# A change to a kernel

A Trainium2 kernel in raw Bass. Each change is traced through the code before it is run; then its result is given, and at the end why.

## The kernel

This version passes the check below. Parts that the changes do not touch are left out, as marked.

~~~python
from contextlib import ExitStack
import concourse.bass as bass
from concourse import mybir
F32 = mybir.dt.float32
I32 = mybir.dt.int32
U32 = mybir.dt.uint32
ALU = mybir.AluOpType
ACT = mybir.ActivationFunctionType
AX_X = mybir.AxisListType.X
P = 128
TILES = 8
SLOTS = 4
LAG = 2
WIN = 128
CHUNK = 256
PAD_DST = 8192
EPS = 1e-5
def gnn_kernel(nc, x, src, dst, w1, b1, gamma, beta, w2, b2, wl, bl, out):
    N, D = x.shape
    E = src.shape[0]
    HID = w1.shape[1]
    DH, HT = D // P, HID // P
    GE = TILES * P
    NG = -(-E // GE)
    TAIL = E - (NG - 1) * GE
    NWIN = -(-N // WIN)
    NCOL = max(N, NWIN * WIN) + WIN
    NB = -(-N // P)
    NCH = N // CHUNK
    REM = N - NCH * CHUNK
    BPC = CHUNK // P
    NP = NG // (2 * SLOTS)
    REST = 2 * (NP - LAG)
    assert NG % (2 * SLOTS) == 0 and NG <= P and NCH % 2 == 0 and 0 < REM <= P and D == 2 * P and HT % 2 == 0
    assert NCH - REST == 2
    assert N < PAD_DST - WIN
    x1_d = nc.dram_tensor("x1_d", (N, D), F32).ap()
    tables = [nc.dram_tensor(f"table{i}_d", (N, D), F32).ap() for i in range(2)]
    h_d = nc.dram_tensor("h_d", ((NCH + 1) * P, HT * CHUNK), F32).ap()
    with ExitStack() as ctx:
        def sb(name, shape, dt=F32):
            return ctx.enter_context(nc.sbuf_tensor(name, shape, dt))
        def sem(name):
            return ctx.enter_context(nc.semaphore(name))
        banks = [ctx.enter_context(nc.psum_tensor(f"bank{i}", [P, 512], F32)) for i in range(8)]
        iota = sb("iota", [P, P])
        iota1 = sb("iota1", [P, P])
        iotap = sb("iotap", [P, 1])
        ident = sb("ident", [P, P])
        before = sb("before", [NG, NG])
        ones = sb("ones", [P, 1])
# ... lines 52 to 58 stand in the diff
        bias_bc = sb("bias_bc", [P, 4, D])
        idx = sb("idx", [P, NG, TILES], I32)
        rel = sb("rel", [P, NG + 1, TILES])
        dst1 = sb("dst1", [P, NG, TILES])
        ctl = sb("ctl", [1, NG, 4], I32)
        early = sb("early", [1, 1], I32)
        least = sb("least", [1, NG])
        late = sb("late", [1, 3, NG])
        acc = sb("acc", [P, DH, NCOL])
        degrow = sb("degrow", [1, NCOL])
        ring = sb("ring", [P, SLOTS, TILES, D])
# ... lines 70 to 75 stand in the diff
        degroot = sb("degroot", [P, NB])
        dinv = sb("dinv", [P, NB])
        stats = sb("stats", [P, HT, NCH + 1, 6])
        bnmv = sb("bnmv", [P, HT, 2])
        bntmp = sb("bntmp", [P, 3, HT])
        bnscale = sb("bnscale", [P, HT])
        bnbias = sb("bnbias", [P, HT])
        xs = sb("xs", [P, 2, BPC, D])
        x1s = sb("x1s", [P, 2, BPC, D])
        ts = sb("ts", [P, 2, BPC, D])
        hs = sb("hs", [P, 2, HT, CHUNK])
        us = sb("us", [P, 2, DH, CHUNK])
        yt = sb("yt", [P, BPC, D])
        lnst = sb("lnst", [P, BPC, 6])
# ... lines 90 to 105 stand in the diff
        s_ptr = sem("s_ptr")
        s_idx = sem("s_idx")
        s_wtp = sem("s_wtp")
        s_wtc = sem("s_wtc")
        s_xl = [sem(f"s_xl{i}") for i in range(2)]
        s_xt = sem("s_xt")
        s_own = sem("s_own")
        s_h = sem("s_h")
        s_stats = sem("s_stats")
        s_hs = sem("s_hs")
        s_hst = [sem(f"s_hst{i}") for i in range(2)]
        s_hl = [sem(f"s_hl{i}") for i in range(2)]
        s_degl = sem("s_degl")
        s_degt = sem("s_degt")
        s_deg = sem("s_deg")
        s_rt = sem("s_rt")
        s_apart = sem("s_apart")
        aggs = [{
            "idxbuf": sem(f"s_idxbuf{a}"),
            "rows": [sem(f"s_rows{a}_{q}") for q in range(SLOTS)],
            "hot": sem(f"s_hot{a}"),
            "sum": sem(f"s_sum{a}"),
            "acc": sem(f"s_acc{a}"),
            "hotx": sem(f"s_hotx{a}"), "sumx": sem(f"s_sumx{a}"), "accx": sem(f"s_accx{a}"),
        } for a in range(4)]
        dense = [{
            "chunk": sem(f"s_chunk{a}"),
            "relu": sem(f"s_relu{a}"),
            "y": sem(f"s_y{a}"),
            "v": sem(f"s_v{a}"),
            "std": sem(f"s_std{a}"),
            "xl": [sem(f"s_dxl{a}_{i}") for i in range(2)],
            "st": [sem(f"s_st{a}_{i}") for i in range(2)],
            "tt": sem(f"s_tt{a}"),
            "self": sem(f"s_self{a}"),
        } for a in range(4)]
        STEPS = [7, 2, 2, 6]
        ADDED, NORMED = 2, 4
        HP = HT // 2
        SUM0, ACC0 = SLOTS, 2
        block = ctx.enter_context(nc.Block())
        def wait(eng, s, n):
            if not isinstance(n, int) or n > 0:
                eng.wait_ge(s, n)
        def wait_apart(eng, s, n):
            wait(eng, s, n)
            if not isinstance(n, int):
                eng.sem_inc(s_apart)
        def order(eng, s):
            n = [0]
            def step(ins):
                n[0] += 1
                ins.then_inc(s, 1)
                eng.wait_ge(s, n[0])
            return step
# ... lines 161 to 174 stand in the diff
                for u in range(2):
                    retire(u, u, 0, both * (LAG + 1) - behind)
            with eng.Fori(LAG + 1, NP) as i:
                for u in range(2):
                    some(i, range(u * SLOTS, (u + 1) * SLOTS))
                    with if_early(eng, True):
                        retire(i * 2 + (u - 2 * LAG), u, i - LAG, i * both + ((u + 1) * SLOTS - behind))
            with if_early(eng, False):
                for u in range(2):
                    retire(u, u, 0, NG)
                with eng.Fori(1, REST // 2) as i:
                    for u in range(2):
                        retire(i * 2 + u, u, i, NG)
            rest()
        LAST = [(NCH - 2, 0, CHUNK, NCH // 2 - 1), (NCH - 1, 1, CHUNK, NCH // 2 - 1), (NCH, 0, REM, NCH // 2)]
        def chunks(eng, body):
            for u in range(2):
                body(u, u, CHUNK, 0)
            with eng.Fori(1, NCH // 2) as i:
# ... lines 194 to 199 stand in the diff
            return [(b, min(P, n - b * P)) for b in range(-(-n // P))]
        def rows_of(t, c, n):
            v = t[bass.ds(c * CHUNK, n), :]
            return v.rearrange("(b p) d -> p b d", p=P) if n == CHUNK else v
        def tile_of(buf, u, n):
            return buf[:, u, :, :] if n == CHUNK else buf[0:n, u, 0, :]
        def halves(bank, n):
            return bank[:, :].rearrange("p (h n) -> p h n", h=DH)[:, :, 0:n]
        def hidden_at(c):
            return h_d[bass.ds(c * P, P), :]
        def stored(eng, a, per):
            eng.wait_ge(dense[a]["st"][0], 16 * per * (NCH // 2 + 1))
            eng.wait_ge(dense[a]["st"][1], 16 * per * (NCH // 2))
# ... lines 213 to 225 stand in the diff
                sp.dma_start(bias_bc[:, i, :], v.rearrange("(a n) -> a n", a=1).to_broadcast([P, D])).then_inc(s_wts, 16)
            def store_hidden(c, u):
                sp.wait_ge(s_hs, c * HP + HP)
                sp.dma_start(hidden_at(c), hs[:, u, :, :].rearrange("p m n -> p (m n)")).then_inc(s_hst[u], 16)
# ... lines 230 to 239 stand in the diff
            sp.dma_start(deg[0:NB - 1, :], degrow[0:1, 0:full]).then_inc(s_degl, 16)
# ... lines 241 to 260 stand in the diff
            dense_io(3, x1_d, ((x1s, out),))
            stored(sp, 3, 1)
        @block.gpsimd
        def _(pool):
            first = TAIL // P * P
            pool.memset(src_i[:, first:GE], 0)
            pool.memset(dst_i[:, first:GE], PAD_DST).then_inc(s_const, 1)
            pool.memset(degrow[:, :], 0.0)
            pool.memset(deg[:, :], 0.0)
            for t, base, step, cm in ((iota, 0, 1, 0), (iota1, 1, 1, 0), (iotap, 0, 0, 1)):
                pool.iota(t[:, :], pattern=[[step, t.shape[1]]], base=base, channel_multiplier=cm,
                          allow_small_or_imprecise_dtypes=True)
            pool.iota(least[:, :], pattern=[[CHUNK, NG // SLOTS], [0, SLOTS]], base=(1 - 2 * LAG) * CHUNK,
                      channel_multiplier=0, allow_small_or_imprecise_dtypes=True)
            pool.memset(rel[:, NG, :], float(PAD_DST))
            pool.memset(ones[:, :], 1.0)
            pool.memset(eps[:, :], EPS).then_inc(s_const, 1)
            def gather(a, table):
                g = aggs[a]
                with pool.Fori(0, NG // SLOTS) as i:
                    for q in range(SLOTS):
                        k = i * SLOTS + q
                        pool.wait_ge(g["sum"], SUM0 + k + 1 - SLOTS)
                        wait_apart(pool, g["idxbuf"], k + 1)
                        for j in range(TILES):
                            at = bass.IndirectOffsetOnAxis(ap=idxbuf[:, q, j:j + 1].bitcast(U32), axis=0)
# ... lines 287 to 298 stand in the diff
            gather(2, tables[1])
            stored(pool, 2, 1)
# ... lines 301 to 314 stand in the diff
                wait(act, s_hst[u], i * 16)
                for pr in range(HP):
                    act.wait_ge(s_stats, c * HP + pr + 1)
                    act.copy(hs[:, u, 2 * pr:2 * pr + 2, 0:n],
                             banks[pr % 2][:, :].rearrange("p (e n) -> p e n", e=2)[:, :, 0:n]).then_inc(s_hs, 1)
            def take(a, c, u, n, need):
                d = dense[a]
                wait(act, d["y"], c - 1)
                wait_apart(act, aggs[a]["acc"], ACC0 + need)
                act.copy(us[:, u, :, 0:n], acc[:, :, cols(c, n)]).then_inc(d["chunk"], 1)
            def finish(a, c, u, n, i):
# ... lines 326 to 335 stand in the diff
                    act.copy(idxbuf[:, q, :], idx[:, k, :]).then_inc(g["idxbuf"], 1)
                def retire(c, u, i, need):
                    if a > 0:
                        take(a, c, u, CHUNK, need)
                    if not isinstance(c, int) or c > 0:
                        finish(a, c - 1, 1 - u, CHUNK, i if u else i - 1)
                def rest():
                    if a > 0:
                        take(a, *LAST[0][0:3], NG)
                    finish(a, REST - 1, 1, CHUNK, REST // 2 - 1)
                    if a > 0:
                        take(a, *LAST[1][0:3], NG)
                    finish(a, *LAST[0])
                    if a > 0:
# ... lines 350 to 390 stand in the diff
                    if j % 4 == 3:
                        ins.then_inc(s_ptr, 1)
            pe.matmul(banks[6][0:1, 0:NG], gcol[:, 0:1], ident[0:NG, 0:NG], start=True, stop=True)
            pe.matmul(banks[6][0:1, P:P + NG], gcol[:, 3:4], ident[0:NG, 0:NG], start=True, stop=True)
            pe.matmul(banks[6][0:1, 2 * P:2 * P + NG], gcol[:, 3:4], before[:, :], start=True, stop=True).then_inc(s_ptr, 1)
            pe.wait_ge(s_idx, 8)
            pe.wait_ge(s_wts, 16 * 12)
            for l in range(3):
# ... lines 399 to 413 stand in the diff
                                        start=(j == 0), stop=(j == TILES - 1))
                ins.then_inc(signal, 1)
            def transpose(buf, bank, u, n):
                for b, rows in blocks(n):
                    for h in range(DH):
                        at = h * CHUNK + b * P
                        ins = pe.transpose(bank[:, at:at + rows], buf[0:rows, u, b, h * P:(h + 1) * P],
                                           ident[0:rows, 0:rows])
                return ins
            def hidden(c, u, n, i):
                pe.wait_ge(s_xl[u], i * 16 + 16)
                transpose(xs, banks[2 + u], u, n).then_inc(s_xt, 1)
                pe.wait_ge(s_own, c + 1)
                for pr in range(HP):
                    wait(pe, s_hs, c * HP + pr - 1)
                    for e in range(2):
                        m = 2 * pr + e
                        for h in range(DH):
                            ins = pe.matmul(banks[pr % 2][:, e * CHUNK:e * CHUNK + n], w1_s[:, h, m * P:(m + 1) * P],
                                            acc[:, h, cols(c, n)], start=(h == 0), stop=(h == DH - 1))
                    ins.then_inc(s_h, 1)
            def transpose_rows(a, c, u, n):
                d = dense[a]
                pe.wait_ge(d["v"], c * STEPS[a] + STEPS[a])
                wait(pe, d["self"], c - 1 if a > 0 else c)
                transpose(ts, banks[u], u, n).then_inc(d["tt"], 1)
            def layer(a, c, u, n):
                d = dense[a]
                pe.wait_ge(d["chunk"], c + 1)
                wait(pe, d["v"], (c - 2) * STEPS[a] + 1)
                for b, rows in blocks(n):
                    for h in range(DH):
                        ins = pe.matmul(banks[2 + u][0:rows, b * D:(b + 1) * D], us[:, u, h, b * P:b * P + rows],
                                        wt_s[:, a - 1, h, :], start=(h == 0), stop=(h == DH - 1))
                ins.then_inc(d["y"], 1)
            def aggregate(a):
                g = aggs[a]
# ... lines 451 to 465 stand in the diff
                    else:
                        layer(a, c, u, CHUNK)
                        if a < 3:
                            transpose_rows(a, c, u, CHUNK)
                def rest():
                    if a == 0:
                        for chunk in LAST:
                            hidden(*chunk)
                        return
                    layer(a, *LAST[0][0:3])
                    layer(a, *LAST[1][0:3])
                    if a < 3:
                        transpose_rows(a, *LAST[0][0:3])
                    layer(a, *LAST[2][0:3])
                    if a < 3:
                        transpose_rows(a, *LAST[1][0:3])
                        transpose_rows(a, *LAST[2][0:3])
                passes(pe, group, retire, rest)
# ... lines 484 to 514 stand in the diff
            step(dve.tensor_reduce(gcol[:, 1:2], mask_f, AX_X, ALU.max))
            dve.tensor_scalar(rel_f, dst_f, gcol[:, 0:1], None, ALU.subtract)
# ... lines 517 to 527 stand in the diff
            dve.tensor_tensor(late[:, 0, :], least[:, :], banks[6][0:1, 0:NG], ALU.is_gt)
            dve.drain()
            dve.tensor_tensor(late[:, 1, :], late[:, 0, :], banks[6][0:1, P:P + NG], ALU.add)
            dve.drain()
            dve.tensor_reduce(late[:, 2, 0:1], late[:, 1, :], AX_X, ALU.max)
# ... lines 533 to 541 stand in the diff
                    dve.tensor_tensor(to, to, bank[0:1, DH * WIN:DH * WIN + WIN], ALU.add)
                to = acc[:, :, bass.ds(start, WIN)]
                return dve.tensor_tensor(to, to, bank[:, 0:DH * WIN].rearrange("p (h n) -> p h n", h=DH), ALU.add)
            def hidden(c, u, n, i, done):
                dve.wait_ge(s_xt, c + 1)
                dve.wait_ge(aggs[0]["acc"], ACC0 + done)
                to = acc[:, :, cols(c, n)]
                dve.tensor_tensor(to, to, halves(banks[2 + u], n), ALU.add).then_inc(s_own, 1)
                for pr in range(HP):
                    dve.wait_ge(s_h, c * HP + pr + 1)
                    for e in range(2):
                        ins = dve.bn_stats(stats[:, 2 * pr + e, c, :], banks[pr % 2][:, e * CHUNK:e * CHUNK + n])
                    ins.then_inc(s_stats, 1)
            def aggregate(a):
                g = aggs[a]
# ... lines 557 to 563 stand in the diff
                    hot_of(k + 1, (q + 1) % 2)
                    wait_apart(dve, g["acc"], ACC0 + k)
                    with dve.If(wide > 0):
                        done = dve.value_load(ctl[0:1, k, 2:3], min_val=0, max_val=NWIN * NG)
                        dve.scalar_tensor_tensor(out=relx[:, 0, :], in0=rel[:, k, :], scalar=float(WIN),
                                                 in1=dst1[:, k, :], op0=ALU.is_ge, op1=ALU.mult)
                        dve.drain()
                        dve.tensor_scalar(relx[:, 1, :], relx[:, 0, :], float(WIN), None, ALU.add)
                        dve.drain()
# ... lines 573 to 579 stand in the diff
                    dve.wait_ge(g["sum"], SUM0 + k + 1)
                    add(a, start, banks[5 + q % 2]).then_inc(g["acc"], 1)
                def retire(c, u, i, done):
# ... lines 583 to 598 stand in the diff
                r = slice(0, rows)
                bank = banks[2 + u][r, 0:nb * D].rearrange("p (b d) -> p b d", d=D)
                y = yt[r, 0:nb, :]
                at = [0]
# ... lines 603 to 612 stand in the diff
                    step(*[dve.scalar_tensor_tensor(out=yt[r, b, :], in0=bank[:, b, :], scalar=scale(b),
# ... lines 614 to 620 stand in the diff
                dve.wait_ge(d["xl"][u], i * 16 + 16)
# ... lines 622 to 638 stand in the diff
            step(dve.tensor_scalar(degsum[:, :], banks[4][:, 0:NB], 1.0, None, ALU.add))
            dve.wait_ge(s_rt, 1)
            step(dve.reciprocal(dinv[:, :], degroot[:, :]))
            dve.wait_ge(s_stats, HP * (NCH + 1))
            for m in range(HT):
                ins = dve.bn_aggr(bnmv[:, m, :], stats[:, m, :, :].rearrange("p c s -> p (c s)"))
            step(ins)
            dve.wait_ge(s_wtc, 4)
            dve.wait_ge(s_rt, 2)
            b1_c, gamma_c, beta_c = (bncol[:, i * HT:(i + 1) * HT] for i in range(3))
            step(dve.reciprocal(bntmp[:, 1, :], bntmp[:, 0, :]))
            step(dve.tensor_tensor(bnscale[:, :], bntmp[:, 1, :], gamma_c, ALU.mult))
            step(dve.tensor_tensor(bntmp[:, 0, :], bnmv[:, :, 0], b1_c, ALU.add))
# ... lines 652 to 658 stand in the diff
_INS = ['x', 'src', 'dst', 'L0_gnn_W1', 'L0_gnn_b1', 'L0_gnn_gamma', 'L0_gnn_beta', 'L0_gnn_W2', 'L0_gnn_b2',
        'L1_gnn_W1', 'L1_gnn_b1', 'L1_gnn_W2', 'L1_gnn_b2', 'L1_gnn_W3', 'L1_gnn_b3']
def kernel(**inputs):
    import numpy as _np
    import concourse.bacc as _bacc
    from concourse import mybir as _mybir
    from concourse.bass_utils import run_bass_kernel_spmd as _run
    nc = _bacc.Bacc("TRN2", target_bir_lowering=False, num_devices=1)
# ... lines 667 to 672 left out
    gnn_kernel(nc, t["x"], t["src"], t["dst"], t["L0_gnn_W1"], t["L0_gnn_b1"], t["L0_gnn_gamma"], t["L0_gnn_beta"],
# ... lines 674 to 677 left out
~~~

## The check

Each version is built for the chip and then run in the instruction-level simulator with its race detector on. The run must end, and the outputs must be finite and agree with the reference within bounds. A version can fail by a data race, a semaphore race, a deadlock, NaN or inf, wrong values, a read of memory that it has not written, or a refusal by the build. The simulator fills memory that was never written with NaN and refuses most reads of bytes that still belong to an earlier tile. The race detector takes semaphore waits and drains, with what follows from them, as order. Queue order serves between TensorE's matmuls and transposes, except in the row-tile case below; on another engine it does not order a compute instruction's write after an earlier compute instruction's read, whatever the distance. It also counts as data races, when nothing orders them, two engines on one PSUM bank and 32-partition quadrant, reads included; two matmuls from different row tiles of one tiling mode into one bank and quadrant; and two Pool instructions in which different Q7 cores both read or both write the same 16 partitions, the cores being counted from each operand's start partition. A wait on an engine's compute instruction covers its earlier compute instructions. Most reads of SBUF or PSUM bytes last written under another tensor's name are refused, padding included.

## Change 1, to the kernel above

~~~diff
--- before.py
+++ after.py
@@ -52,7 +52,6 @@
         eps = sb("eps", [P, 1])
         w1_s = sb("w1_s", [P, DH, HID])
         w2_s = sb("w2_s", [P, HT, D])
-        wraw = sb("wraw", [P, 3, DH, D])
         wt_s = sb("wt_s", [P, 3, DH, D])
         bnrow = sb("bnrow", [3 * HT, P])
         bncol = sb("bncol", [P, 3 * HT])
@@ -70,6 +69,7 @@
         idxbuf = sb("idxbuf", [P, SLOTS, TILES], I32)
         hot = sb("hot", [P, 2, TILES, WIN])
         hotx = sb("hotx", [P, TILES, WIN])
+        hotsum = sb("hotsum", [P, 3, WIN])
         relx = sb("relx", [P, 2, TILES])
         deg = sb("deg", [NB, P])
         degsum = sb("degsum", [P, NB])
@@ -90,16 +90,17 @@
         lnmv = sb("lnmv", [P, BPC, 2])
         lnstd = sb("lnstd", [P, BPC])
         lnrec = sb("lnrec", [P, BPC])
-        flat = ring[:, :, :, :].rearrange("p s t d -> p (s t d)")
-        def stage(i):
-            return flat[0:NG, i * GE:(i + 1) * GE]
-        dst_i, src_i = stage(0).bitcast(I32), stage(1).bitcast(I32)
-        dst_f, src_f, rel_f, dst1_f = stage(2), stage(3), stage(4), stage(5)
-        mask_f = stage(6)
+        spare = hs[0:NG, :, :, :].rearrange("p b m n -> p (b m n)")
+        dst_i, src_i = spare[:, 0:GE].bitcast(I32), spare[:, GE:2 * GE].bitcast(I32)
+        dst_f, src_f = spare[:, 2 * GE:3 * GE], spare[:, 3 * GE:4 * GE]
+        rel_f, dst1_f = (t[0:NG, :, :, :].rearrange("p s b d -> p (s b d)") for t in (x1s, ts))
+        mask_f = us[0:NG, :, :, :].rearrange("p s h n -> p (s h n)")
         gcol = sb("gcol", [NG, 6])
-        hT = flat[:, 0:2 * HT * CHUNK].rearrange("p (b m n) -> p b m n", b=2, m=HT)
+        wraw = [hotx[:, i * 4:i * 4 + 4, :].rearrange("p t w -> p (t w)").rearrange("p (h d) -> p h d", h=DH)
+                for i in range(2)] + [yt[:, :, :]]
+        hT = ring[:, :, :, :].rearrange("p s t d -> p (s t d)")[:, 0:2 * HT * CHUNK].rearrange("p (b m n) -> p b m n", b=2, m=HT)
         s_const = sem("s_const")
-        s_edge = sem("s_edge")
+        s_edge = [sem(f"s_edge{i}") for i in range(2)]
         s_wts = sem("s_wts")
         s_setup = sem("s_setup")
         s_edgef = sem("s_edgef")
@@ -161,14 +162,17 @@
         def if_early(eng, want):
             flag = eng.value_load(early[0:1, 0:1], min_val=0, max_val=1)
             return eng.If(flag > 0) if want else eng.If(flag < 1)
-        def passes(eng, group, retire, rest, ahead=False):
+        def passes(eng, group, retire, rest, ahead=False, between=None):
             both = 2 * SLOTS
             behind = SLOTS if ahead else 0
             def some(i, gs):
                 for g in gs:
                     group(i * both + g, g % SLOTS, i * 2 + g // SLOTS)
             if ahead:
-                some(0, range(both))
+                some(0, range(SLOTS))
+                if between is not None:
+                    between()
+                some(0, range(SLOTS, both))
             with eng.Fori(1 if ahead else 0, LAG + 1) as i:
                 some(i, range(both))
             with if_early(eng, True):
@@ -194,6 +198,19 @@
                 for u in range(2):
                     body(i * 2 + u, u, CHUNK, i)
             body(NCH, 0, REM, NCH // 2)
+        def kept_first(eng, body):
+            body(0, NCH, 0, REM, 0)
+            body(1, NCH - 1, 1, CHUNK, 0)
+            for u in range(2):
+                body(2 + u, u, u, CHUNK, 1)
+            with eng.Fori(2, NCH // 2) as i:
+                for u in range(2):
+                    body(i * 2 + u, i * 2 + (u - 2), u, CHUNK, i)
+            body(NCH, NCH - 2, 0, CHUNK, NCH // 2)
+        def step_chunk(s):
+            if isinstance(s, int) and s < 2:
+                return (NCH, REM) if s == 0 else (NCH - 1, CHUNK)
+            return s - 2, CHUNK
         def cols(c, n):
             return bass.ds(c * CHUNK, n)
         def blocks(n):
@@ -213,13 +230,13 @@
         @block.sync
         def _(sp):
             sp.wait_ge(s_const, 1)
-            for t, e in ((dst_i, dst), (src_i, src)):
-                sp.dma_start(t[0:NG - 1, :], e[0:(NG - 1) * GE].rearrange("(g e) -> g e", e=GE)).then_inc(s_edge, 16)
-                sp.dma_start(t[NG - 1:NG, 0:TAIL], e[(NG - 1) * GE:E].rearrange("(a e) -> a e", a=1)).then_inc(s_edge, 16)
+            for t, e in ((src_i, src), (dst_i, dst)):
+                sp.dma_start(t[0:NG - 1, :], e[0:(NG - 1) * GE].rearrange("(g e) -> g e", e=GE)).then_inc(s_edge[t is dst_i], 16)
+                sp.dma_start(t[NG - 1:NG, 0:TAIL], e[(NG - 1) * GE:E].rearrange("(a e) -> a e", a=1)).then_inc(s_edge[t is dst_i], 16)
             sp.dma_start(w1_s[:, :, :], w1.rearrange("(h p) n -> p h n", p=P)).then_inc(s_wts, 16)
             sp.dma_start(w2_s[:, :, :], w2.rearrange("(m p) n -> p m n", p=P)).then_inc(s_wts, 16)
             for l in range(3):
-                sp.dma_start(wraw[:, l, :, :], wl[l].rearrange("(h p) n -> p h n", p=P)).then_inc(s_wts, 16)
+                sp.dma_start(wraw[l], wl[l].rearrange("(h p) n -> p h n", p=P)).then_inc(s_wts, 16)
             for i, v in enumerate((b1, gamma, beta)):
                 sp.dma_start(bnrow[i * HT:(i + 1) * HT, :], v.rearrange("(m p) -> m p", p=P)).then_inc(s_wts, 16)
             for i, v in enumerate((b2, *bl)):
@@ -230,10 +247,9 @@
             def hidden_io(c, u, n, i):
                 wait(sp, s_xt, c - 1)
                 sp.dma_start(tile_of(xs, u, n), rows_of(x, c, n)).then_inc(s_xl[u], 16)
-                if not isinstance(c, int) or c > 0:
+                if not isinstance(c, int) or 0 < c < NCH:
                     store_hidden(c - 1, 1 - u)
             chunks(sp, hidden_io)
-            store_hidden(NCH, 0)
             sp.wait_ge(aggs[0]["acc"], ACC0 + NG)
             sp.wait_ge(s_const, 2)
             full = (NB - 1) * P
@@ -241,20 +257,22 @@
             sp.dma_start(deg[NB - 1:NB, 0:N - full], degrow[0:1, full:N]).then_inc(s_degl, 16)
             def dense_io(a, source, stores):
                 d, K = dense[a], STEPS[a]
-                def load(c, u, n, i):
+                def body(s, c, u, n, i):
                     if source is not None:
-                        wait(sp, d["v"], (c - 2) * K + ADDED)
+                        wait(sp, d["v"], (s - 2) * K + ADDED)
                         sp.dma_start(tile_of(xs, u, n), rows_of(source, c, n)).then_inc(d["xl"][u], 16)
-                def store(c, u, n):
-                    sp.wait_ge(d["v"], c * K + K)
+                    if not isinstance(s, int) or s > 0:
+                        store(s - 1, 1 - u)
+                def store(s, u):
+                    c, n = step_chunk(s) if a == 0 else (s, REM if isinstance(s, int) and s == NCH else CHUNK)
+                    sp.wait_ge(d["v"], s * K + K)
                     for buf, t in stores:
                         sp.dma_start(rows_of(t, c, n), tile_of(buf, u, n)).then_inc(d["st"][u], 16)
-                def body(c, u, n, i):
-                    load(c, u, n, i)
-                    if not isinstance(c, int) or c > 0:
-                        store(c - 1, 1 - u, CHUNK)
-                chunks(sp, body)
-                store(NCH, 0, REM)
+                if a == 0:
+                    kept_first(sp, body)
+                else:
+                    chunks(sp, lambda c, u, n, i: body(c, c, u, n, i))
+                store(NCH, 0)
             dense_io(0, x, ((x1s, x1_d), (ts, tables[0])))
             dense_io(1, None, ((ts, tables[1]),))
             dense_io(2, None, ((ts, tables[0]),))
@@ -287,12 +305,13 @@
                             pool.indirect_dma_start(out=ring[:, q, j, :], out_offset=None, in_=table[:, :],
                                                     in_offset=at).then_inc(g["rows"][q], 16)
             gather(0, x)
-            pool.wait_ge(s_hst[0], 16 * (NCH // 2 + 1))
-            pool.wait_ge(s_hst[1], 16 * (NCH // 2))
-            def load_hidden(c, u, n, i):
-                wait(pool, dense[0]["relu"], c - 1)
-                pool.dma_start(hs[:, u, :, :].rearrange("p m n -> p (m n)"), hidden_at(c)).then_inc(s_hl[u], 16)
-            chunks(pool, load_hidden)
+            pool.wait_ge(s_hst[0], 16 * (NCH // 2))
+            pool.wait_ge(s_hst[1], 16 * (NCH // 2 - 1))
+            def load_hidden(s, c, u, n, i):
+                if not isinstance(s, int) or s > 1:
+                    pool.wait_ge(dense[0]["relu"], s - 1)
+                    pool.dma_start(hs[:, u, :, :].rearrange("p m n -> p (m n)"), hidden_at(c)).then_inc(s_hl[u], 16)
+            kept_first(pool, load_hidden)
             stored(pool, 0, 2)
             gather(1, tables[0])
             stored(pool, 1, 1)
@@ -301,14 +320,14 @@
             gather(3, tables[0])
         @block.scalar
         def _(act):
-            def own_term(a, c, u, n):
+            def own_term(a, s, c, u, n):
                 d = dense[a]
-                wait_apart(act, d["tt"], c + 1)
+                wait_apart(act, d["tt"], s + 1)
                 act.copy(acc[:, :, cols(c, n)], halves(banks[u], n)).then_inc(d["self"], 1)
-            def roots(a, c, n):
+            def roots(a, s, n):
                 d = dense[a]
                 rows, nb = min(n, P), len(blocks(n))
-                act.wait_ge(d["v"], c * STEPS[a] + NORMED)
+                act.wait_ge(d["v"], s * STEPS[a] + NORMED)
                 act.activation(lnstd[0:rows, 0:nb], lnmv[0:rows, 0:nb, 1], ACT.Sqrt,
                                bias=eps[0:rows, :]).then_inc(d["std"], 1)
             def keep_hidden(c, u, n, i):
@@ -326,10 +345,10 @@
                 if a == 0:
                     keep_hidden(c, u, n, i)
                 elif a < 3:
-                    own_term(a, c, u, n)
+                    own_term(a, c, c, u, n)
                 else:
                     roots(a, c, n)
-            def aggregate(a):
+            def aggregate(a, between=None):
                 g = aggs[a]
                 def group(k, q, i):
                     wait(act, g["rows"][q], i * (16 * TILES))
@@ -350,41 +369,44 @@
                         take(a, *LAST[2][0:3], NG)
                     finish(a, *LAST[1])
                     finish(a, *LAST[2])
-                passes(act, group, retire, rest, ahead=True)
-            act.wait_ge(s_idx, 8)
-            for l in range(3):
-                act.wait_ge(s_wtp, l + 1)
-                act.copy(wt_s[:, l, :, :], halves(banks[2 + l], D)).then_inc(s_wtc, 1)
-            act.wait_ge(s_wtp, 4)
-            act.copy(bncol[:, :], banks[7][:, 0:3 * HT]).then_inc(s_wtc, 1)
-            aggregate(0)
+                passes(act, group, retire, rest, ahead=True, between=between)
+            def weights():
+                for l in range(3):
+                    act.wait_ge(s_wtp, l + 1)
+                    act.copy(wt_s[:, l, :, :], halves(banks[2 + l], D)).then_inc(s_wtc, 1)
+                act.wait_ge(s_wtp, 4)
+                act.copy(bncol[:, :], banks[7][:, 0:3 * HT]).then_inc(s_wtc, 1)
+                act.wait_ge(s_idx, 8)
+            act.wait_ge(s_idx, 2)
+            aggregate(0, weights)
             act.wait_ge(s_deg, 1)
             act.activation(degroot[:, :], degsum[:, :], ACT.Sqrt).then_inc(s_rt, 1)
             act.wait_ge(s_deg, 3)
             act.activation(bntmp[:, 0, :], bnmv[:, :, 1], ACT.Sqrt, bias=eps[:, :]).then_inc(s_rt, 1)
             act.wait_ge(s_deg, 9)
-            def mlp(c, u, n, i):
+            def mlp(s, c, u, n, i):
                 d = dense[0]
-                act.wait_ge(s_hl[u], i * 16 + 16)
-                wait(act, d["y"], c - 1)
+                wait(act, s_hl[u], i * 16)
+                wait(act, d["y"], s - 1)
                 for m in range(HT):
                     ins = act.activation(hT[:, u, m, 0:n], hs[:, u, m, 0:n], ACT.Relu,
                                          scale=bnscale[:, m:m + 1], bias=bnbias[:, m:m + 1])
                 ins.then_inc(d["relu"], 1)
-                if not isinstance(c, int) or c > 1:
-                    own_term(0, c - 2, u, CHUNK)
-                if not isinstance(c, int) or c > 0:
-                    roots(0, c - 1, CHUNK)
-            chunks(act, mlp)
-            own_term(0, NCH - 1, 1, CHUNK)
-            roots(0, NCH, REM)
-            own_term(0, NCH, 0, REM)
+                if not isinstance(s, int) or s > 1:
+                    c2, n2 = step_chunk(s - 2)
+                    own_term(0, s - 2, c2, u, n2)
+                if not isinstance(s, int) or s > 0:
+                    roots(0, s - 1, step_chunk(s - 1)[1])
+            kept_first(act, mlp)
+            own_term(0, NCH - 1, NCH - 3, 1, CHUNK)
+            roots(0, NCH, CHUNK)
+            own_term(0, NCH, NCH - 2, 0, CHUNK)
             for a in range(1, 4):
                 aggregate(a)
         @block.tensor
         def _(pe):
-            pe.wait_ge(s_edgef, 1)
             for i, t in enumerate((src_f, rel_f, dst1_f)):
+                pe.wait_ge(s_edgef, 1 + (i > 0))
                 for j in range(TILES):
                     ins = pe.transpose(banks[2 * i + j // 4][:, (j % 4) * P:(j % 4) * P + NG],
                                        t[:, j * P:(j + 1) * P], ident[0:NG, 0:NG])
@@ -399,15 +421,13 @@
                 for ih in range(DH):
                     for oh in range(DH):
                         at = ih * D + oh * P
-                        ins = pe.transpose(banks[2 + l][:, at:at + P], wraw[:, l, oh, ih * P:(ih + 1) * P], ident[:, :])
+                        ins = pe.transpose(banks[2 + l][:, at:at + P], wraw[l][:, oh, ih * P:(ih + 1) * P], ident[:, :])
                 ins.then_inc(s_wtp, 1)
             pe.transpose(banks[7][:, 0:3 * HT], bnrow[:, :], ident[0:3 * HT, 0:3 * HT]).then_inc(s_wtp, 1)
             pe.wait_ge(s_wtc, 4)
-            def sums(a, bank, rows, hots, signal):
+            def sums(a, bank, rows, hots, total, signal):
                 if a == 0:
-                    for j in range(TILES):
-                        pe.matmul(bank[0:1, DH * WIN:DH * WIN + WIN], ones[:, :], hots[:, j, :],
-                                  start=(j == 0), stop=(j == TILES - 1))
+                    pe.matmul(bank[0:1, DH * WIN:DH * WIN + WIN], ones[:, :], total, start=True, stop=True)
                 for h in range(DH):
                     for j in range(TILES):
                         ins = pe.matmul(bank[:, h * WIN:(h + 1) * WIN], rows[:, j, h * P:(h + 1) * P], hots[:, j, :],
@@ -451,15 +471,16 @@
                 pe.sem_inc(g["sum"], SUM0)
                 def group(k, q, i):
                     wide = pe.value_load(ctl[0:1, k, 1:2], min_val=0, max_val=1)
-                    pe.wait_ge(g["hot"], k + 1)
+                    pe.wait_ge(g["hot"], (k + 1) * (2 if a == 0 else 1))
                     pe.wait_ge(g["rows"][q], i * (16 * TILES) + 16 * TILES)
                     with pe.If(wide > 0):
                         done = pe.value_load(ctl[0:1, k, 2:3], min_val=0, max_val=NWIN * NG)
                         with pe.Fori(0, NWIN) as w:
-                            pe.wait_ge(g["hotx"], done + w + 1)
-                            sums(a, banks[7], ring[:, q, :, :], hotx, g["sumx"])
+                            pe.wait_ge(g["hotx"], (done + w) * (2 if a == 0 else 1) + (2 if a == 0 else 1))
+                            sums(a, banks[7], ring[:, q, :, :], hotx, hotsum[:, 2, :], g["sumx"])
                     pe.wait_ge(g["acc"], ACC0 + k - 1)
-                    sums(a, banks[5 + q % 2], ring[:, q, :, :], hot[:, q % 2, :, :], g["sum"])
+                    sums(a, banks[5 + q % 2], ring[:, q, :, :], hot[:, q % 2, :, :],
+                         hotsum[:, q % 2, :], g["sum"])
                 def retire(c, u, i, done):
                     if a == 0:
                         hidden(c, u, CHUNK, i)
@@ -484,31 +505,37 @@
             aggregate(0)
             pe.wait_ge(s_degl, 32)
             pe.transpose(banks[4][:, 0:NB], deg[:, :], ident[0:NB, 0:NB]).then_inc(s_degt, 1)
-            def mlp(c, u, n, i):
+            def mlp(s, c, u, n, i):
                 d = dense[0]
-                pe.wait_ge(d["relu"], c + 1)
-                wait(pe, d["v"], (c - 2) * STEPS[0] + 1)
+                pe.wait_ge(d["relu"], s + 1)
+                wait(pe, d["v"], (s - 2) * STEPS[0] + 1)
                 for b, rows in blocks(n):
                     for m in range(HT):
                         ins = pe.matmul(banks[2 + u][0:rows, b * D:(b + 1) * D], hT[:, u, m, b * P:b * P + rows],
                                         w2_s[:, m, :], start=(m == 0), stop=(m == HT - 1))
-                    if b == 0:
-                        if not isinstance(c, int) or c > 0:
-                            transpose_rows(0, c - 1, 1 - u, CHUNK)
+                    if b == 0 and (not isinstance(s, int) or s > 0):
+                        transpose_rows(0, s - 1, 1 - u, step_chunk(s - 1)[1])
                 ins.then_inc(d["y"], 1)
-            chunks(pe, mlp)
-            transpose_rows(0, NCH, 0, REM)
+            kept_first(pe, mlp)
+            transpose_rows(0, NCH, 0, CHUNK)
             for a in range(1, 4):
                 aggregate(a)
         @block.vector
         def _(dve):
             step = order(dve, s_setup)
             dve.wait_ge(s_const, 2)
+            dve.tensor_scalar(ident[:, :], iota[:, :], iotap[:, :], None, ALU.is_equal)
             dve.tensor_scalar(before[:, :], iota[0:NG, 0:NG], iotap[0:NG, :], float(NWIN), ALU.is_gt, ALU.mult)
-            dve.tensor_scalar(ident[:, :], iota[:, :], iotap[:, :], None, ALU.is_equal)
-            dve.wait_ge(s_edge, 64)
-            dve.tensor_copy(src_f, src_i)
+            dve.wait_ge(s_edge[0], 32)
+            dve.tensor_copy(src_f, src_i).then_inc(s_edgef, 1)
+            dve.wait_ge(s_edge[1], 32)
             step(dve.tensor_copy(dst_f, dst_i))
+            def by_edge(n, t):
+                for e in range(2):
+                    dve.wait_ge(s_ptr, 2 * n + e + 1)
+                    dve.tensor_copy(t[:, 0:NG, 4 * e:4 * e + 4].rearrange("p g t -> p t g"),
+                                    banks[2 * n + e][:, :].rearrange("p (t g) -> p t g", g=P)[:, :, 0:NG]).then_inc(s_idx, 1)
+            by_edge(0, idx)
             dve.tensor_reduce(gcol[:, 0:1], dst_f, AX_X, ALU.min)
             step(dve.scalar_tensor_tensor(out=mask_f, in0=dst_f, scalar=float(PAD_DST), in1=dst_f, op0=ALU.is_lt,
                                           op1=ALU.mult))
@@ -517,11 +544,8 @@
             dve.tensor_scalar(dst1_f, dst_f, 1.0, None, ALU.add)
             step(dve.tensor_tensor(gcol[:, 2:3], gcol[:, 1:2], gcol[:, 0:1], ALU.subtract))
             dve.tensor_scalar(gcol[:, 3:4], gcol[:, 2:3], float(WIN), None, ALU.is_ge).then_inc(s_edgef, 1)
-            for n, t in enumerate((idx, rel, dst1)):
-                for e in range(2):
-                    dve.wait_ge(s_ptr, 2 * n + e + 1)
-                    dve.tensor_copy(t[:, 0:NG, 4 * e:4 * e + 4].rearrange("p g t -> p t g"),
-                                    banks[2 * n + e][:, :].rearrange("p (t g) -> p t g", g=P)[:, :, 0:NG]).then_inc(s_idx, 1)
+            by_edge(1, rel)
+            by_edge(2, dst1)
             dve.wait_ge(s_ptr, 7)
             dve.tensor_copy(ctl[:, :, 0:3].rearrange("p g c -> p c g"),
                             banks[6][0:1, 0:3 * P].rearrange("p (c g) -> p c g", g=P)[:, :, 0:NG]).then_inc(s_idx, 1)
@@ -533,9 +557,12 @@
             dve.drain()
             dve.tensor_scalar(early[:, :], late[:, 2, 0:1], 0.5, None, ALU.is_lt).then_inc(s_idx, 1)
             dve.memset(acc[:, :, :], 0.0).then_inc(s_setup, 1)
-            def one_hot(out, at, numbers):
-                return dve.tensor_tensor(out, at.unsqueeze(2).to_broadcast([P, TILES, WIN]),
-                                         numbers[:, :].unsqueeze(1).to_broadcast([P, TILES, WIN]), ALU.is_equal)
+            def one_hot(a, out, at, numbers, total, signal, n):
+                dve.tensor_tensor(out, at.unsqueeze(2).to_broadcast([P, TILES, WIN]),
+                                  numbers[:, :].unsqueeze(1).to_broadcast([P, TILES, WIN]), ALU.is_equal).then_inc(signal, 1)
+                if a == 0:
+                    dve.wait_ge(signal, n * 2 + 1)
+                    dve.tensor_reduce(total, out.rearrange("p t w -> p w t"), AX_X, ALU.add).then_inc(signal, 1)
             def add(a, start, bank):
                 if a == 0:
                     to = degrow[0:1, bass.ds(start, WIN)]
@@ -557,7 +584,7 @@
                 dve.sem_inc(g["acc"], ACC0)
                 def hot_of(k, slot):
                     dve.wait_ge(g["sum"], SUM0 + k - 1)
-                    one_hot(hot[:, slot, :, :], rel[:, k, :], iota).then_inc(g["hot"], 1)
+                    one_hot(a, hot[:, slot, :, :], rel[:, k, :], iota, hotsum[:, slot, :], g["hot"], k)
                 def group(k, q, i):
                     start = dve.value_load(ctl[0:1, k, 0:1], min_val=0, max_val=N - 1)
                     wide = dve.value_load(ctl[0:1, k, 1:2], min_val=0, max_val=1)
@@ -573,7 +600,7 @@
                         with dve.Fori(0, NWIN) as w:
                             dve.tensor_scalar(relx[:, 1, :], relx[:, 1, :], -float(WIN), None, ALU.add)
                             dve.drain()
-                            one_hot(hotx[:, :, :], relx[:, 1, :], iota1).then_inc(g["hotx"], 1)
+                            one_hot(a, hotx[:, :, :], relx[:, 1, :], iota1, hotsum[:, 2, :], g["hotx"], done + w)
                             dve.wait_ge(g["sumx"], done + w + 1)
                             add(a, w * WIN, banks[7]).then_inc(g["accx"], 1)
                             dve.wait_ge(g["accx"], done + w + 1)
@@ -583,16 +610,16 @@
                     if a == 0:
                         hidden(c, u, CHUNK, i, done)
                     else:
-                        rows_done(a, c, u, CHUNK, i)
+                        rows_done(a, c, c, u, CHUNK, i)
                 def rest():
                     for chunk in LAST:
                         if a == 0:
                             hidden(*chunk, NG)
                         else:
-                            rows_done(a, *chunk)
+                            rows_done(a, chunk[0], *chunk)
                 hot_of(0, 0)
                 passes(dve, group, retire, rest)
-            def rows_done(a, c, u, n, i):
+            def rows_done(a, s, c, u, n, i):
                 d, K = dense[a], STEPS[a]
                 rows, bs = min(n, P), blocks(n)
                 nb = len(bs)
@@ -603,10 +630,10 @@
                 def step(*ins, apart=False):
                     at[0] += 1
                     ins[-1].then_inc(d["v"], 1)
-                    (wait_apart if apart or at[0] == K else wait)(dve, d["v"], c * K + at[0])
+                    (wait_apart if apart or at[0] == K else wait)(dve, d["v"], s * K + at[0])
                 def scale(b):
                     return dinv[r, bass.ds(c * BPC + b, 1)]
-                dve.wait_ge(d["y"], c + 1)
+                dve.wait_ge(d["y"], s + 1)
                 if a == 0:
                     step(dve.tensor_tensor(y, bank, bias_bc[r, 0:1, :].to_broadcast([rows, nb, D]), ALU.add))
                 else:
@@ -614,7 +641,7 @@
                                                     in1=bias_bc[r, a, :], op0=ALU.mult, op1=ALU.add) for b in range(nb)])
                 if a in (1, 2):
                     wait(dve, d["st"][u], i * 16)
-                    wait(dve, d["tt"], c - 1)
+                    wait(dve, d["tt"], s - 1)
                     step(*[dve.tensor_scalar(ts[r, u, b, :], yt[r, b, :], 0.0, scale(b), ALU.max, ALU.mult)
                            for b in range(nb)])
                     return
@@ -622,17 +649,18 @@
                 step(dve.scalar_tensor_tensor(out=y, in0=y, scalar=0.0, in1=xs[r, u, 0:nb, :], op0=ALU.max, op1=ALU.add))
                 step(*[dve.bn_stats(lnst[r, b, :], yt[r, b, :]) for b in range(nb)], apart=True)
                 step(*[dve.bn_aggr(lnmv[r, b, :], lnst[r, b, :]) for b in range(nb)])
-                dve.wait_ge(d["std"], c + 1)
+                dve.wait_ge(d["std"], s + 1)
                 step(dve.reciprocal(lnrec[r, 0:nb], lnstd[r, 0:nb]))
                 wait(dve, d["st"][u], i * (32 if a == 0 else 16))
                 step(*[dve.tensor_scalar(x1s[r, u, b, :], yt[r, b, :], lnmv[r, b, 0:1], lnrec[r, b:b + 1],
                                          ALU.subtract, ALU.mult) for b in range(nb)])
                 if a == 0:
-                    wait(dve, d["tt"], c - 1)
+                    wait(dve, d["tt"], s - 1)
                     step(*[dve.tensor_scalar(ts[r, u, b, :], x1s[r, u, b, :], scale(b), None, ALU.mult)
                            for b in range(nb)])
             dve.wait_ge(s_setup, 5)
             dve.wait_ge(s_idx, 8)
+            dve.wait_ge(s_wtp, 3)
             aggregate(0)
             step = order(dve, s_deg)
             dve.wait_ge(s_degt, 1)
@@ -652,7 +680,7 @@
             step(dve.tensor_tensor(bntmp[:, 2, :], b1_c, bntmp[:, 0, :], ALU.subtract))
             step(dve.tensor_tensor(bntmp[:, 1, :], bntmp[:, 2, :], bnscale[:, :], ALU.mult))
             step(dve.tensor_tensor(bnbias[:, :], bntmp[:, 1, :], beta_c, ALU.add))
-            chunks(dve, lambda c, u, n, i: rows_done(0, c, u, n, i))
+            kept_first(dve, lambda s, c, u, n, i: rows_done(0, s, c, u, n, i))
             for a in range(1, 4):
                 dve.wait_ge(dense[a - 1]["self"], NCH + 1)
                 aggregate(a)
~~~

### Trace

1. Hunks in order.
- `wraw` is dropped as a tensor, and `hotsum` [P,3,WIN] is added.
- Edge staging moves from `ring` to `hs` (`spare`), `x1s`, `ts` and `us`. `wraw` becomes views of `hotx` and `yt`. `s_edge` becomes two semaphores.
- `passes` gains `between`. `kept_first` and `step_chunk` are new: step 0 is chunk NCH, step 1 is NCH-1, and step s is chunk s-2.
- Sync: edge loads are reordered, weights go to the new views, the last two hidden chunks are no longer stored, and `dense_io` counts by step.
- Pool: lower `s_hst` waits, and `load_hidden` only from step 2.
- Scalar: `weights` sits inside `aggregate(0)`, and `mlp` runs by step.
- Tensor: `s_edgef` is waited at 1 and then at 2, the degree sum uses `hotsum`, `hot`/`hotx` waits double for a=0, and `mlp` runs by step.
- Vector: `by_edge` is split, `one_hot` gains a reduce, `rows_done` takes s, and there is a new wait on `s_wtp`.

2. Staging shapes. GE = 1024. `x1s` and `ts` hold 2*2*256 = 1024 per partition, and `us` holds 2*2*256 = 1024. `spare` needs 4096 and `hs` holds 512*HT, enough when HT is at least 8; HID is not printed. `hotx` holds 1024, two weight views of 512, and `yt` holds 512. All are views of the same named tensors, so no foreign-name read arises.

3. Edge chain. Pool memsets end in `s_const` 1, then sync loads src into `s_edge[0]` (32) and dst into `s_edge[1]` (32). Vector waits 32 on each. The src copy gives `s_edgef` 1, and `ident` is issued ahead of it, so PE's `pe.wait_ge(s_edgef, 1 + (i > 0))` covers both. `by_edge(0, idx)` waits `s_ptr` 1 and 2, which need only `s_edgef` 1. No cycle. The `step` calls still lead up to `s_setup` 5 with the `acc` memset.

4. Could `hotx` or `yt` be overwritten while weights are still needed? PE reads them in the transposes ending in `s_wtp` 3, and Vector has `dve.wait_ge(s_wtp, 3)` before `aggregate(0)`. Closed.

5. Could `between` deadlock? Scalar copies `idxbuf` groups 0..3 after `s_idx` 2, then takes weights at `s_wtp` 1..4. PE gives those after `s_idx` 8 and the weight loads, neither of which needs Scalar's later groups. PE then passes `s_wtc` 4. It closes.

6. `hotsum`. For k=0 the one-hot raises `hot` to 1, Vector waits `n * 2 + 1` = 1, and the reduce raises it to 2. PE waits (0+1)*2 = 2. For k=1 the wait is 3, the reduce gives 4, and PE waits 4. A slot is rewritten at k+2 after `g["sum"]` reaches SUM0+k+1, which is PE's group k. The wide path waits 2*(done+w)+2, and `sumx` guards slot 2. The matmul operands are [P,1] and [P,128] fp32 in SBUF, writing one row of the same bank. It holds.

7. Hidden stores. `hidden_io` at c stores c-1 for 0 < c < NCH, so chunks 0..NCH-2 are stored: NCH/2 on slot 0 and NCH/2-1 on slot 1. Pool waits exactly 16 times those. `keep_hidden` of NCH waits `s_hst[0]` at 16*(NCH/2), met by the store of NCH-2.

8. Kept chunks: does Scalar read `hs` before its own last copies land? The `degroot` activation follows the copies and raises `s_rt`. Vector waits `s_rt` 1 and 2 and reaches `s_deg` 9, which Scalar waits for. A wait on an engine's compute instruction covers its earlier compute instructions, so the copies are ordered. Ring reuse as `hT` is ordered through PE's `s_degt`, which follows its aggregate. Closed.

9. Reloads. Step 2 waits `relu` 1 and loads chunk 0 into slot 0; Scalar waits `s_hl[0]` 16. Step NCH (chunk NCH-2, i = NCH/2) waits 16*NCH/2, and the loads at steps 2,4..NCH number NCH/2. In `mlp`, s=2 runs `own_term` for chunk NCH with REM, and s=3 for NCH-1. The tail takes NCH-3 at slot 1 and NCH-2 at slot 0. PE's transposes use the same steps. The counts agree.

10. What did the removed `store_hidden(NCH, 0)` carry? Its line was `sp.wait_ge(s_hs, c * HP + HP)`, that is, all NCH+1 chunks copied by Scalar. Scalar's copy waits `s_stats`, Vector waits `s_h`, and PE issues that after its transposes of `xs`. So this wait also told sync that the last `xs` tiles had been read.

11. Sync now runs as follows. For c=NCH: `wait(sp, s_xt, c - 1)`, so chunks 0..NCH-2 are transposed, then the load of chunk NCH into `xs` slot 0, with no store. Next come `sp.wait_ge(aggs[0]["acc"], ACC0 + NG)`, `s_const` 2, two `deg` loads whose `s_degl` sync does not wait for, and `dense_io(0, ...)`. Its step 0 calls `wait(sp, d["v"], (s - 2) * K + ADDED)` = -2*7+2 = -12, skipped by `n > 0`. It then loads chunk NCH of x into `xs[0:REM, 0, 0, :]`. Step 1 computes -5, also skipped, and loads `xs` slot 1 before `store(0)` waits for anything.

12. Does the `acc` wait stand in for the lost one? `g["acc"]` reaches ACC0+NG when Vector adds group NG-1. PE calls `hidden(*chunk)` for `LAST` in `rest()`, after all its groups, and Vector's `hidden` for these chunks waits on `acc` at ACC0+NG, so they come after that value. Nothing about the transposes of chunk NCH-1 (reading `xs` slot 1) or NCH (reading slot 0) precedes it. `s_xt` was waited only to NCH-1.

13. Hence the dense load into slot 0 is unordered with PE's `transpose(xs, banks[2 + u], u, n)` for chunk NCH. It is also unordered with the earlier DMA that wrote the same bytes, since sync never waits that load's `s_xl[0]` completion. The Trainium skill's DMA page says two DMAs through the same queue are not ordered and the completion semaphore is the order available. Slot 1 has the same conflict with the transpose of NCH-1.

14. Remaining places. The final sync `store(NCH, 0)` uses chunk NCH-2 with CHUNK for a=0 and chunk NCH with REM otherwise. The `st` counts stay 2 per step for a=0 and 1 otherwise. No other fault shows.

15. Ranking: the unordered `xs` loads stand on every path through the code, because no wait covers them whatever the timing. Overwritten rows could also give wrong values, but the detector would report first. The unprinted HID (step 2) is a lesser doubt. The forecast is a data race on `xs` at the start of the first dense pass.

Verdict before the run: it fails with a data race (chance of passing: 5 in 100).

### Result

The version failed with a data race.

~~~text
RaceCondition: Single-core race (core 0)
WRITE(xs) without proper synchronization with prior op WRITE(xs) that updates s_xl0 to 208, but this WRITE only waited on s_xl0 >= 192. Both are SDMA packets (numbered per (queue, engine) ring, over the whole run, in the order their producers registered them): prior is packets on HWDGE queue of SP (qSPDynamicHW) engines 0,1 (#63 on engine 0); current is packets on HWDGE queue of SP (qSPDynamicHW) engines 0,1 (#66 on engine 0): same ring (engine 0), but no packet from #63 up to (not including) #66 carries DMB or WB, and a bit on the later packet itself orders nothing before it. Remedy: DMB or W [cut]
Prior Instruction I-127 :  SP DMACopy wait:S[s_xt]>=23 out=[dt.float32@xs_set:[[1024, 106], [1, 256]]] in=[dt.float32@in_x_dram_set+1572864:[[256, 106], [1, 256]]] queue=qSPDynamicHW mode=Copy oob_is_err=True cce_op=AluOpType.bypass single_packet=False ant_dge_precooked=True  update:S[s_xl0]+=16
Current Instruction I-132 :  SP DMACopy out=[dt.float32@xs_set:[[1024, 106], [1, 256]]] in=[dt.float32@in_x_dram_set+1572864:[[256, 106], [1, 256]]] queue=qSPDynamicHW mode=Copy oob_is_err=True cce_op=AluOpType.bypass single_packet=False ant_dge_precooked=True  update:S[s_dxl0_0]+=16
~~~

## Trying a fix

Steps 10 to 13 found it. With NCH = 24, I-127 (`s_xt` >= 23) is the hidden pass's load into `xs` slot 0, raising `s_xl0` to 208. I-132 is dense step 0's load, with only 192 covered. A repair can make sync await all NCH + 1 transposes.

~~~diff
--- before.py
+++ after.py
@@ -274,4 +274,5 @@
                     chunks(sp, lambda c, u, n, i: body(c, c, u, n, i))
                 store(NCH, 0)
+            sp.wait_ge(s_xt, NCH + 1)
             dense_io(0, x, ((x1s, x1_d), (ts, tables[0])))
             dense_io(1, None, ((ts, tables[1]),))
~~~

PE raises `s_xt` to 25 only after waiting for `s_xl[0]` at 208 and for the last full load of slot 1, and after reading both slots, so one wait orders both dense loads after the earlier writes and reads. PE reaches that count before it waits for `s_degl`, and both `deg` loads are issued first, so no cycle arises. The remaining risk is a second fault in the reordered dense pass; its step counts and slots agree on recount. Chance of passing: 88 in 100.

The patched version passed the check.

The run confirms that one wait on `s_xt` closes the reported pair; the patched version was not run on a chip. Slot 1's pair never had a message of its own, so its part rests on the code. The patch cures the fault, and the stores that the change dropped stay dropped. It gives up the overlap of the first dense load of `xs` with the last hidden transposes. No printed line shows another place to mend.

## Why change 1 failed

The Trainium skill's DMA page gives the rule: sharing a queue does not order a DMA's write after an earlier DMA's write. A wait that follows from the earlier DMA's full completion count does. Before the change the wait inside `store_hidden(NCH, 0)` protected these lines. Through Scalar, Vector and PE it implied the last transpose, and PE starts that one only after its load has landed.

On a chip the values likely survive (not run): chunk 24 goes again to slot 0 and chunk 23 again to slot 1, from the same unchanged `x` rows, so each overwrite repeats the same bytes.

The trace in hindsight. Steps 10 to 13 decided it, and they hold. Step 13 names both the earlier write, which the detector reported, and PE's read.

False is step 15, "Overwritten rows could also give wrong values": steps 0 and 1 of the dense pass reload chunks NCH and NCH-1 into the slots that already hold those same rows of `x`, so the bytes do not change.

Step 2 left HT open because HID is not printed. The patched version keeps the same staging views and passes, which settles that doubt.

To carry over. When a change deletes a store or copy, list what its wait also implied for the other buffers that its engine goes on to use, and check the next pass's first loads, whose own waits are skipped at low counts. For harm on the chip, compare the bytes that the two writes carry.
